# A change to a kernel

A Trainium2 kernel in raw Bass. Each change is traced through the code before it is run; then its result is given, and at the end why.

## The inputs

The reference program's inputs, by name, type and shape:

~~~text
x: float32 [1250, 512]
src: int32 [40000]
dst: int32 [40000]
edge_weight1: float32 [40000, 1]
L0_gnn_eps: float32 [4]
L0_gnn_We: float32 [4, 1, 512]
L0_gnn_be: float32 [4, 512]
L0_gnn_W1: float32 [4, 512, 512]
L0_gnn_b1: float32 [4, 512]
L0_gnn_gamma: float32 [4, 512]
L0_gnn_beta: float32 [4, 512]
L0_gnn_W2: float32 [4, 512, 512]
L0_gnn_b2: float32 [4, 512]
~~~

## The kernel

This version passes the check below. Parts that the changes do not touch are left out, as marked.

~~~python
import itertools
import numpy as np
import concourse.bass as bass
from concourse import mybir
from contextlib import ExitStack
def gnn_layers(nc, x_pad, src_t, src_late, dst_t, w_t, We, be, W1, W2, b2, vectors, eps, out):
    fp32 = mybir.dt.float32
    bf16 = mybir.dt.bfloat16
    fp32r = mybir.dt.float32r
    i32 = mybir.dt.int32
    u8 = mybir.dt.uint8
    fp16 = mybir.dt.float16
    ALU = mybir.AluOpType
    ACT = mybir.ActivationFunctionType
    P = 128
# ... lines 16 to 18 left out
    BLOCKS = x_pad.shape[0] // P
# ... lines 20 to 34 left out
    GUARD = 2 * P
# ... lines 36 to 57 left out
    LONG = 8
    LONG_A_STEP = STEP // LONG
    LONG_RUNS = LONG_A_STEP * len(SORTED)
# ... lines 61 to 67 left out
    KEY_BITS, NODE_SHIFT = 17, 6
    MOVES = 10
    KINDS = 3
    FIRST_RUNS, LATER_RUNS = slice(0, LONG_A_STEP), slice(LONG_A_STEP, LONG_RUNS)
    THREE_RUNS = slice(LONG_A_STEP, LONG_RUNS, 2)
    EXTRA_RUNS = slice(2 * LONG_A_STEP + 1, LONG_RUNS, LONG_A_STEP)
    TWO_RUNS = [slice(LONG_A_STEP + 1, LONG_A_STEP + 2), slice(LONG_A_STEP + 3, LONG_RUNS, LONG_A_STEP)]
    THIRDS = (LONG_RUNS - LONG_A_STEP) // 2
    EXTRAS = list(range(LONG_RUNS)[EXTRA_RUNS])
    FIRST_EXTRA = LONG - 3
    EXTRA_TILES = len(EXTRAS) + LONG_A_STEP
    EXTRAS_BEFORE = EXTRA_TILES - 2
    SOON_STAGED = 7
    LATER_EXTRAS, FIRST_EXTRAS = slice(0, len(EXTRAS)), slice(len(EXTRAS), EXTRA_TILES)
    EARLY_BELOW = 3 * P - MARGIN + 34
    LANES_OF = [(0, LONG_RUNS), (LONG_RUNS, 2 * LONG_RUNS), (3 * LONG_RUNS, 3 * LONG_RUNS + THIRDS)]
    REST_LANES = (2 * LONG_RUNS, 3 * LONG_RUNS)
    EARLY_LANES = (3 * LONG_RUNS + THIRDS, 3 * LONG_RUNS + THIRDS + LONG_A_STEP)
    REST_TILES = LONG - 2
    assert EARLY_LANES[1] == P
    def kind_from(pair):
        return P * NEAR_BLOCKS[2 * pair] - MARGIN
    near_ws = nc.dram_tensor("near_ws", (P + EXTRA_TILES, 2, P), fp32, kind="Internal").ap()
# ... lines 91 to 97 stand in the diff
        return 3 if run in range(LONG_RUNS)[THREE_RUNS] or run in EXTRAS else 2
    IN_WINDOW = [[0, 3, 1, 2], [4, 5, 6, 7], [2, 0, 3, 1], [4, 5, 6, 7]]
    IN_FIRST = [[(2, 3, 2, 3), (0, 1, 0, 1), (5, 4, 5, 4), (6, 7, 6, 7)]] * 2
    def first_quads():
        return [[(4 * q + win, PAIR * (q // 4) + LONG * (win // 2) + IN_FIRST[q // 4][q % 4][win], win)
                 for win in range(WINDOWS)] for q in range(QUADS)]
    def sorted_quads():
        return [[(4 * q + win, PAIR * (q // 4) + LONG * (win // 2) + IN_WINDOW[win][q % 4], win)
                 for win in range(WINDOWS)] for q in range(QUADS)]
    STEPS = [first_quads()] + [sorted_quads() for i in SORTED[1:]] + [FINAL]
    def is_near(i, tile):
        return i in SORTED and (tile % LONG < nears(LONG_A_STEP * i + tile // LONG)
                                or i == 0 and tile % LONG == FIRST_EXTRA)
    def is_early(i, tile):
        return i == 0 and 2 <= tile % LONG < 2 + EARLY_TILES
    NEAR_TILES = [(i, q, slot, tile) for i in SORTED for q in range(QUADS)
                  for slot, tile, _ in STEPS[i][q] if is_near(i, tile)]
    TILES_A_LAYER = len(NEAR_TILES)
    NEAR_NUMBER = {(i, tile): k for k, (i, q, slot, tile) in enumerate(NEAR_TILES)}
    def lane_of(k):
        i, _, _, tile = NEAR_TILES[k]
        run = LONG_A_STEP * i + tile // LONG
        if i == 0 and tile % LONG == FIRST_EXTRA:
            return P + len(EXTRAS) + run
        if tile % LONG == 2 and run in EXTRAS:
            return P + EXTRAS.index(run)
        return LANES_OF[tile % LONG][0] + (run if tile % LONG < 2 else (run - LONG_A_STEP) // 2)
    def pair_of(k):
        i, _, _, tile = NEAR_TILES[k]
        return 0 if i == 0 and tile % LONG == FIRST_EXTRA else tile % LONG + (i == 0)
    def near_through(i, q):
        return sum((j, p) <= (i, q) for j, p, _, _ in NEAR_TILES)
    LEAD = 4
    def made_at(l):
        places = {}
        for k, (i, q, _, tile) in enumerate(NEAR_TILES):
            soonest = 0 if l == 0 and i == 0 and tile % LONG == FIRST_EXTRA else -1
            places.setdefault(max(QUADS * i + q - LEAD, soonest), []).append(k)
        return places
    def matched_at(l):
        places = {}
        for place, tiles in made_at(l).items():
            places.setdefault(max(place - 2, 1 if l == 0 and place >= 0 else -1), []).extend(tiles)
# ... lines 141 to 146 stand in the diff
    EARLY_BLOCKS = ORDER[:WRITTEN[0]]
    assert sorted(EARLY_BLOCKS) == [0, 1, 2, 3, BLOCKS - 1]
    PLACES = [(part, b) for part in range(PARTS) for b in range(2)]
    IN_PARTS = [k for k, b in enumerate(ORDER) if b in NEAR_BLOCKS]
    PARTS_A_LAYER = len(IN_PARTS)
    def parts_done(k):
        return sum(m <= k for m in IN_PARTS)
    ONEHOTS = 10
    ELSEWHERE = [{tile for tile in range(STEP) if is_near(i, tile)} for i in range(BLOCKS)]
    ELSEWHERE[BLOCKS - 1] |= set(ROW_TILES)
    LANDINGS = [[[16 * sum(tile not in ELSEWHERE[i] for _, tile, _ in quad) for quad in STEPS[i]]
# ... lines 158 to 163 left out
    with ctx:
# ... lines 165 to 173 left out
        src_onehot = sb("src_onehot", [P, 2 * ONEHOTS, P], fp32r)
# ... lines 175 to 201 left out
        def of_runs(array, runs, times=1):
            some = array[:, runs, :].rearrange("p r j -> p j r")
            return some.unsqueeze(2).to_broadcast([P, LONG, times, some.shape[2]])
# ... lines 205 to 225 left out
        extra_src = sb("extra_src", [P, P], u8)
        extra_w = hT[:, 0, GUARD:GUARD + 2 * P].bitcast(fp32r).rearrange("p (v n) -> p v n", v=2)
        extra_key = sb("extra_key", [P, EXTRA_TILES], i32)
        extra_ints = sb("extra_ints", [P, 2, EXTRA_TILES], i32)
        extra_values = sb("extra_values", [P, 2, EXTRA_TILES])
        extra_edges = hT[:, 0, GUARD + 2 * P:GUARD + 2 * P + 2 * LONG * EXTRA_TILES].rearrange("p (e j v) -> p e j v", j=LONG, v=2)
        minus_place = sb("minus_place", [P, EXTRA_TILES, LONG])
# ... lines 233 to 245 left out
        local_all = sb("local_all", [P, T_PAD])
# ... lines 247 to 294 left out
        extra_ps = h_ps[:, 2, 0:2 * EXTRA_TILES].rearrange("p (e v) -> p e v", v=2)
        extra_turned_ps = h_ps[:, 0:2, :]
# ... lines 297 to 329 left out
        sort_pe = sem("sort_pe")
# ... lines 331 to 336 left out
        near_w_written = sem("near_w_written")
        w_rows = [sem(f"w_rows{k}") for k in range(ONEHOTS // 2)]
# ... lines 339 to 345 left out
        extra_kept = sem("extra_kept")
        extra_parted = sem("extra_parted")
        extra_split = sem("extra_split")
        extra_turned = sem("extra_turned")
        extra_hi_ready = sem("extra_hi_ready")
        extra_src_ready = sem("extra_src_ready")
        extra_w_ready = sem("extra_w_ready")
# ... lines 353 to 364 left out
        table_written = [sem(f"table_written{g}") for g in range(len(WRITTEN))]
# ... lines 366 to 420 left out
        def w_rows_count(l, k):
            uses = len(range(k % len(w_rows), TILES_A_LAYER, len(w_rows)))
# ... lines 423 to 429 left out
        def rest_of_last(l):
            return y_ps[TILES_A_LAYER % 2][:, 0:D // 2].rearrange("p (c n) -> p c n", n=P)
# ... lines 432 to 442 left out
        def group_of(k):
            return next(g for g, n in enumerate(WRITTEN) if k < n)
        def written_count(g, times):
            once = 16 * sum(len(real_rows(b)) for k, b in enumerate(ORDER) if group_of(k) == g)
            return times * once + (times - 1) * 16 * len(real_rows(ORDER[-1])) * (g == len(WRITTEN) - 1)
# ... lines 448 to 451 left out
        def spread_place(k):
            return SPREAD_AT[lane_of(k)]
        def spread_group(k):
            return next(g for g, group in enumerate(SPREAD) if any(a <= lane_of(k) < z for a, z in group))
# ... lines 456 to 460 left out
        turned_rows = by_turn(pair_ps[1], 0, 4), by_turn(y_ps[1], 2 * P, 2)
# ... lines 462 to 465 left out
        def placings(turned):
            first, last = turned
            early_lanes = slice(*EARLY_LANES)
            return [(THREE_RUNS, slice(3, 7), first[:, rest_lanes(THREE_RUNS), :]),
                    (THREE_RUNS, slice(7, 8), last[:, rest_lanes(THREE_RUNS), 0:1]),
                    (EXTRA_RUNS, slice(3, 7), first[:, rest_lanes(EXTRA_RUNS), :]),
                    (EXTRA_RUNS, slice(7, 8), last[:, rest_lanes(EXTRA_RUNS), 0:1]),
# ... lines 473 to 476 left out
                    (FIRST_RUNS, slice(2, 5), first[:, early_lanes, 0:3]),
                    (FIRST_RUNS, slice(6, 8), first[:, rest_lanes(FIRST_RUNS), 0:2])]
# ... lines 479 to 490 left out
        def lo_part(k, layer):
            b = ORDER[k]
            if b in NEAR_BLOCKS:
                at = b - NEAR_BLOCKS[0]
                nc.vector.wait_ge(hi_ready, PARTS_A_LAYER * layer + parts_done(k))
                nc.vector.tensor_tensor(table_parts[0:USED, 1, at, :], table_stage(b)[0:USED, :], table_parts[0:USED, 0, at, :],
                                        ALU.subtract).then_inc(lo_ready, 1)
# ... lines 498 to 500 left out
        def _(sp):
# ... lines 502 to 518 left out
            def load_We_rows(l):
                sp.wait_ge(We_parts_ready, l + 1)
                for part, We_part in enumerate((We_hi, We_lo)):
                    for p in range(USED, P):
                        sp.dma_start(table_parts[p:p + 1, part, :, :].bitcast(fp32),
                                     We_part[0:1, :].bitcast(fp32).unsqueeze(1).to_broadcast(
                                         [1, len(NEAR_BLOCKS), D])).then_inc(We_rows, 16)
            def load_w_rows(l, k):
                if k >= ONEHOTS:
                    sp.wait_ge(tile_gathered, TILES_A_LAYER * l + k + 1 - ONEHOTS)
                at = 2 * (k % ONEHOTS)
                if k >= len(w_rows):
                    sp.wait_ge(w_rows[k % len(w_rows)], w_rows_count(l, k - len(w_rows)))
                sp.dma_start(src_onehot[USED:P, at:at + 2, :].bitcast(fp32),
                             near_ws[lane_of(k), :, :].unsqueeze(1).to_broadcast(
                                 [RESERVED, 2, P])).then_inc(w_rows[k % len(w_rows)], 16)
# ... lines 535 to 555 left out
            load_W1(0)
            def spread_src(g):
                for a, z in SPREAD[g]:
                    at = SPREAD_AT[a]
                    sp.dma_start(src_bc[0:USED, at:at + z - a, :].rearrange("q b p -> q (b p)"),
                                 near_srcs[a:z, :].rearrange("(o b) p -> o (b p)", o=1).to_broadcast(
                                     [USED, (z - a) * P])).then_inc(src_spread[g], 16)
            sp.wait_ge(sort_act, NEAR_SRC_READY)
            sp.dma_start(near_srcs[0:P, :], near_src[:, :]).then_inc(near_src_written, 16)
            sp.wait_ge(near_src_written, 16)
            spread_src(0)
# ... lines 567 to 582 stand in the diff
                    sp.wait_ge(table_written[g], written_count(g, l + 1))
                sp.wait_ge(row_places_ready, 1)
                for k in range(ONEHOTS, TILES_A_LAYER):
                    load_w_rows(l, k)
                    if k - ONEHOTS < len(PIECES):
                        load_rows(*PIECES[k - ONEHOTS])
                for piece in PIECES[TILES_A_LAYER - ONEHOTS:]:
                    load_rows(*piece)
                for landed_rows in rows_landed:
                    sp.wait_ge(landed_rows, 16 * P * (l + 1))
                sp.wait_ge(quad_summed[7], BLOCKS * (l + 1))
# ... lines 594 to 609 left out
                else:
# ... lines 611 to 613 left out
                    sp.wait_ge(tile_gathered, TILES_A_LAYER * (l + 1))
                    for k in range(BLOCKS - 1):
                        sp.wait_ge(staged, BLOCKS * (l + 1) + k + 1)
                        write_block(k)
                        if k == 0:
                            for m in range(ONEHOTS):
                                load_w_rows(l + 1, m)
                        if k == WRITTEN[0]:
# ... lines 622 to 626 left out
            for g in range(len(WRITTEN)):
# ... lines 628 to 630 left out
        def _(pool):
# ... lines 632 to 653 left out
            def layer_begins(l):
                for g in range(len(WRITTEN)):
                    pool.wait_ge(table_written[g], written_count(g, l + 1))
                pool.wait_ge(x_updated, BLOCKS * l + 1)
            def gather_early(l):
# ... lines 659 to 661 left out
                pool.wait_ge(lo_ready, PARTS_A_LAYER * l + parts_done(WRITTEN[0] - 1))
                if l:
                    pool.wait_ge(x_updated, BLOCKS * (l - 1) + WRITTEN[0] + 1)
# ... lines 665 to 696 left out
        def _(act):
# ... lines 698 to 706 left out
            all_runs = slice(0, LONG_RUNS)
            nc.scalar.copy(lane_runs(weights, (0, 3 * LONG_RUNS), 3), of_runs(negw_runs, all_runs, 3))
            nc.scalar.copy(lane_runs(weights, LANES_OF[2]), of_runs(negw_runs, THREE_RUNS))
            nc.scalar.copy(lane_runs(weights, EARLY_LANES), of_runs(negw_runs, FIRST_RUNS)).then_inc(sort_act, 1)
# ... lines 711 to 735 left out
            for e in range(EXTRAS_BEFORE):
                make_extra_onehot(e)
                if e == EXTRAS_BEFORE - 2:
                    act.wait_ge(staged, WRITTEN[0])
                    hi_part(WRITTEN[0] - 1)
# ... lines 741 to 751 left out
            for k in range(WRITTEN[0], BLOCKS):
                act.wait_ge(staged, k + 1)
                hi_part(k)
            act.wait_ge(extra_summed, EXTRA_TILES)
            nc.scalar.copy(extra_key[:, :], extra_ps[:, :, 0])
            nc.scalar.copy(extra_values[:, 1, :], extra_ps[:, :, 1]).then_inc(extra_kept, 1)
            act.wait_ge(extra_turned, 1)
            nc.scalar.mul(extra_w[0:EXTRA_TILES, 0, :], extra_turned_ps[0:EXTRA_TILES, 1, :], -0.5).then_inc(extra_hi_ready, 1)
# ... lines 760 to 785 left out
            def make_tiles(l, place):
                for k in MADE[l].get(place, []):
                    i, q, slot, _ = NEAR_TILES[k]
                    if k == 0:
                        for g in range(len(WRITTEN)):
# ... lines 791 to 793 left out
                    act.wait_ge(tile_gathered, TILES_A_LAYER * l + k + 1)
# ... lines 795 to 943 left out
        def _(dve):
            done = [0]
            def then_wait(ins):
                done[0] += 1
                ins.then_inc(prep, 1)
                dve.wait_ge(prep, done[0])
# ... lines 950 to 962 left out
            then_wait(nc.vector.tensor_scalar(within[:, :], src_all[:, 0:SORTED_TILES], float(MARGIN), None, ALU.add))
            nc.vector.memset(near[:, :, :, :], 0.0)
            then_wait(nc.vector.tensor_scalar(within[:, :], within[:, :], P - 1, None, ALU.bitwise_and))
            within_runs = within[:, :].rearrange("p (r j) -> p r j", j=LONG)
            then_wait(nc.vector.tensor_scalar(chosen_any[:, :, :], within_runs, float(USED), None, ALU.is_lt))
            def match(c, runs, tiles, pair):
                some = near_from[:, runs, tiles]
                then_wait(nc.vector.scalar_tensor_tensor(some, sorted_src[:, runs, tiles], float(kind_from(pair)),
                                                         chosen_any[:, runs, tiles], ALU.is_ge, ALU.mult))
                return nc.vector.scalar_tensor_tensor(near[:, c, runs, tiles], sorted_src[:, runs, tiles],
                                                      float(kind_from(pair) + 2 * P), some, ALU.is_lt, ALU.mult)
            for c in range(KINDS):
                then_wait(match(c, THREE_RUNS if c == 2 else LATER_RUNS, slice(0, LONG - 1), c))
                if c == 2:
                    then_wait(match(c, EXTRA_RUNS, slice(0, LONG - 1), c))
                if c < 2:
                    then_wait(match(c, FIRST_RUNS, slice(c, LONG - 1 + c), c + 1))
            first_src = sorted_src[:, FIRST_RUNS, :]
            first_from = near_from[:, FIRST_RUNS, :]
            nc.vector.memset(near_first[:, :, :], 0.0)
            then_wait(nc.vector.scalar_tensor_tensor(first_from, first_src, float(EARLY_BELOW), chosen_any[:, FIRST_RUNS, :],
                                                     ALU.is_ge, ALU.mult))
            then_wait(nc.vector.scalar_tensor_tensor(near_first[:, :, 0:LONG - 1], first_src[:, :, 0:LONG - 1],
                                                     float(kind_from(0) + 2 * P), first_from[:, :, 0:LONG - 1], ALU.is_lt, ALU.mult))
            then_wait(nc.vector.tensor_scalar(first_from, first_src, float(P * (BLOCKS - 1) - MARGIN), None, ALU.is_ge))
            nc.vector.scalar_tensor_tensor(near[:, 2, FIRST_RUNS, :], first_src, float(EARLY_BELOW),
                                           first_from, ALU.is_lt, ALU.add).then_inc(sort_dve, 1)
            then_wait(nc.vector.tensor_scalar(minus_from[:, :], part[:, :], float(LONG_A_STEP), None, ALU.is_lt))
            for low, op in ((LANES_OF[1][0], ALU.is_ge), (LANES_OF[1][0], ALU.is_ge),
                            (LANES_OF[1][0] + LONG_A_STEP, ALU.is_lt), (LANES_OF[2][0], ALU.is_ge)):
                then_wait(nc.vector.scalar_tensor_tensor(minus_from[:, :], part[:, :], float(low), minus_from[:, :], op, ALU.add))
            then_wait(nc.vector.tensor_scalar(minus_from[:, :], minus_from[:, :], float(-2 * P), float(2 * P - kind_from(0)),
                                              ALU.mult, ALU.add))
            nc.vector.tensor_copy(src_fast[:, :], src_all[:, :]).then_inc(sort_dve, 1)
            dve.wait_ge(dst_loaded, 16)
            then_wait(nc.vector.tensor_scalar(row_all[:, :], dst_all[:, :], float(MARGIN), None, ALU.add))
            dve.sem_inc(row_ready, 1)
            then_wait(nc.vector.tensor_tensor(rest[:, :], row_all[:, :], starts[:, :], ALU.subtract))
            then_wait(nc.vector.tensor_scalar(local_all[:, :], rest[:, :], 0.0, None, ALU.is_lt))
            then_wait(nc.vector.scalar_tensor_tensor(rest[:, :], rest[:, :], float(PLACED - 1), local_all[:, :],
                                                     ALU.is_gt, ALU.add))
# ... lines 1004 to 1008 left out
            def local_of(a, z, run):
                return nc.vector.tensor_tensor(
                    local_all[:, a:z].rearrange("p (r k) -> p r k", k=run),
                    row_all[:, a:z].rearrange("p (r k) -> p r k", k=run), window_begins(a, z, run), ALU.subtract)
# ... lines 1013 to 1015 left out
            nc.vector.tensor_tensor(run_keys[:, :, :], sorted_rows, bases[:, :, 0:1].to_broadcast([P, LONG_RUNS, LONG]), ALU.subtract)
            nc.vector.tensor_tensor(moved[:, :, 0:LONG - 1], sorted_rows[:, :, 1:LONG],
                                    bases[:, :, 1:2].to_broadcast([P, LONG_RUNS, LONG - 1]), ALU.subtract)
# ... lines 1019 to 1023 left out
            last = nc.vector.scalar_tensor_tensor(fast_tiles(rest)[:, :, 1:LONG], moved[:, :, 0:LONG - 1], 0.0,
                                                  fast_tiles(rest)[:, :, 1:LONG], ALU.is_lt, ALU.add)
            then_wait(last)
            then_wait(nc.vector.scalar_tensor_tensor(rest[:, :], local_all[:, :], 0.0, rest[:, :], ALU.is_lt, ALU.add))
            nc.vector.scalar_tensor_tensor(rest[:, :], local_all[:, :], float(WIN - 1), rest[:, :],
                                           ALU.is_gt, ALU.add, accum_out=counts[:, 0:1])
            then_wait(nc.vector.tensor_copy(run_delta[:, :], base_ps[:, 0:SORTED_TILES:LONG]))
            nc.vector.tensor_tensor(run_delta[:, :], base_ps[:, 1:SORTED_TILES:LONG],
                                    run_delta[:, :], ALU.subtract)
            dve.wait_ge(sort_pe, BEFORE_COUNTED)
            all_runs = slice(0, LONG_RUNS)
            PARTED = [(0, all_runs, CHOSEN), (1, all_runs, CHOSEN), (2, LATER_RUNS, CHOSEN), (2, FIRST_RUNS, EARLY_CHOSEN)]
            for m, (c, runs, size) in enumerate(PARTED):
                last = nc.vector.scalar_tensor_tensor(chosen[c][:, runs, :], before_ps[c][:, runs, :], float(size),
                                                      near[:, c, runs, :], ALU.is_le, ALU.mult, accum_out=counts[:, 1 + m:2 + m])
            last = nc.vector.scalar_tensor_tensor(chosen_first[:, :, :], before_first_ps, float(CHOSEN), near_first[:, :, :],
                                                  ALU.is_le, ALU.mult, accum_out=counts[:, 1 + len(PARTED):2 + len(PARTED)])
            then_wait(last)
            dve.sem_inc(bad_counted, 1)
            nc.vector.tensor_tensor(minus_place[:, LATER_EXTRAS, :], before_ps[2][:, EXTRA_RUNS, :], chosen[2][:, EXTRA_RUNS, :],
                                    ALU.mult)
            then_wait(nc.vector.tensor_tensor(minus_place[:, FIRST_EXTRAS, :], before_first_ps, chosen_first[:, :, :], ALU.mult))
            nc.vector.tensor_scalar(minus_place[:, :, :], minus_place[:, :, :], -1.0, 1.0, ALU.mult, ALU.add)
            for c in range(KINDS):
                for part_c, runs, size in PARTED:
                    if part_c == c:
                        nc.vector.scalar_tensor_tensor(moved[:, runs, :], before_ps[c][:, runs, :], float(size),
                                                       edge_at[:, runs, :], ALU.min, ALU.subtract)
                        if c == 0:
                            last = nc.vector.tensor_scalar(before_any[:, runs, :], before_ps[c][:, runs, :], float(size), None,
                                                           ALU.min)
                        else:
                            last = nc.vector.scalar_tensor_tensor(before_any[:, runs, :], before_ps[c][:, runs, :], float(size),
                                                                  before_any[:, runs, :], ALU.min, ALU.add)
                then_wait(last)
                for runs, to in ([(all_runs, LANES_OF[c])] if c < 2 else [(THREE_RUNS, LANES_OF[2]), (FIRST_RUNS, EARLY_LANES)]):
                    last = nc.vector.scalar_tensor_tensor(moves[:, :, to[0]:to[1]].rearrange("p j r -> p r j"), moved[:, runs, :],
                                                          -1.0, chosen[c][:, runs, :], ALU.mult, ALU.mult)
                if c == 0:
                    last = nc.vector.tensor_tensor(chosen_any[:, :, :], chosen[0], chosen[1], ALU.add)
                then_wait(last)
            nc.vector.scalar_tensor_tensor(before_any[:, FIRST_RUNS, :], before_first_ps, float(CHOSEN),
                                           before_any[:, FIRST_RUNS, :], ALU.min, ALU.add)
            then_wait(nc.vector.tensor_tensor(chosen_any[:, :, :], chosen_any[:, :, :], chosen[2], ALU.add))
            then_wait(nc.vector.tensor_tensor(chosen_any[:, FIRST_RUNS, :], chosen_any[:, FIRST_RUNS, :], chosen_first[:, :, :],
                                              ALU.add))
            nc.vector.scalar_tensor_tensor(moves[:, :, REST_LANES[0]:REST_LANES[1]].rearrange("p j r -> p r j"),
                                           chosen_any[:, :, :], 0.0, before_any[:, :, :], ALU.is_equal, ALU.mult)
            then_wait(nc.vector.scalar_tensor_tensor(run_keys[:, :, :], sorted_src, float(1 << NODE_SHIFT), run_keys[:, :, :],
                                                     ALU.mult, ALU.add))
            nc.vector.tensor_copy(extra_edges[:, LATER_EXTRAS, :, 0], run_keys[:, EXTRA_RUNS, :])
            nc.vector.tensor_copy(extra_edges[:, FIRST_EXTRAS, :, 0], run_keys[:, FIRST_RUNS, :])
            nc.vector.tensor_copy(lane_runs(keys, (0, 3 * LONG_RUNS), 3), of_runs(run_keys, all_runs, 3))
            nc.vector.tensor_copy(lane_runs(keys, LANES_OF[2]), of_runs(run_keys, THREE_RUNS))
            nc.vector.tensor_copy(lane_runs(keys, EARLY_LANES), of_runs(run_keys, FIRST_RUNS)).then_inc(sort_dve, 1)
            def make_onehot(to, at, tiles):
                return nc.vector.tensor_tensor(
                    to, cols_ps[:, 0:WIN].unsqueeze(1).to_broadcast([P, tiles, WIN]),
                    local_all[:, at:at + tiles].unsqueeze(2).to_broadcast([P, tiles, WIN]), ALU.is_equal)
            def make_src_onehot(l, k):
                if k >= ONEHOTS:
                    dve.wait_ge(tile_gathered, TILES_A_LAYER * l + k + 1 - ONEHOTS)
# ... lines 1086 to 1088 left out
                at = 2 * (k % ONEHOTS)
                nodes = node_in_ps if k >= FIRST_MATCHED else node_in[:, :]
                nc.vector.tensor_tensor(
                    src_onehot[0:USED, at:at + 2, :], nodes[0:USED, :].unsqueeze(2).to_broadcast([USED, 2, P]),
# ... lines 1093 to 1098 left out
            then_wait(nc.vector.tensor_scalar(negw_all[:, :], w_all[:, :], -1.0, None, ALU.mult))
            dve.sem_inc(sort_dve, 1)
            nc.vector.tensor_copy(negw_fast[:, :], negw_all[:, :]).then_inc(sort_dve, 1)
            nc.vector.tensor_copy(extra_edges[:, LATER_EXTRAS, :, 1], fast_tiles(negw_all)[:, EXTRA_RUNS, :])
            nc.vector.tensor_copy(extra_edges[:, FIRST_EXTRAS, :, 1], fast_tiles(negw_all)[:, FIRST_RUNS, :])
            dve.wait_ge(bad_summed, 1)
            nc.vector.tensor_scalar(ok[:, 0:1], bad_ps[:, 0:1], 0.0, None, ALU.is_equal)
            for m, (c, runs, size) in enumerate(PARTED):
                of_kind = (THIRDS + len(EXTRAS) if (c, runs) == (2, LATER_RUNS) else len(range(LONG_RUNS)[runs])) * size
                nc.vector.tensor_scalar(ok[:, 1 + m:2 + m], bad_ps[:, 1 + m:2 + m], float(of_kind), None, ALU.is_equal)
            m = len(PARTED)
            last = nc.vector.tensor_scalar(ok[:, 1 + m:2 + m], bad_ps[:, 1 + m:2 + m], float(LONG_A_STEP * CHOSEN), None,
# ... lines 1111 to 1116 left out
            for g, at in enumerate(windows):
                last = nc.vector.tensor_scalar(place_in[at, :], part[at, :], float(-WIN * g), None, ALU.add)
            then_wait(last)
            nc.vector.scalar_tensor_tensor(mask[:, :], node[:, :], float(N), mask_lo[:, :], ALU.is_lt, ALU.mult)
            for g, at in enumerate(windows):
                pairs = 2 * len(SORTED)
                for a, z, begins in ((0, pairs, LONG_WINDOWS), (pairs, 2 * BLOCKS - 1, RUNS)):
                    nc.vector.tensor_scalar(target[at, a:z], base_ps[at, PAIR * a + begins[g]:PAIR * z:PAIR],
                                            place_in[at, 0:1], None, ALU.add)
                first = whole + SHORT_RUNS[g]
                last = nc.vector.tensor_scalar(target[at, 2 * BLOCKS - 1:2 * BLOCKS], base_ps[at, first:first + 1],
                                               place_in[at, 0:1], None, ALU.add)
            then_wait(last)
            then_wait(nc.vector.tensor_tensor(target[:, :], target[:, :], starts[:, 0:T_PAD:PAIR], ALU.subtract))
# ... lines 1131 to 1137 left out
            def keep_w(b):
                dve.wait_ge(w_placed, b + 1)
                return nc.vector.tensor_reduce(w_sum[:, b:b + 1], w_sum_ps, mybir.AxisListType.X, ALU.add)
            dve.sem_inc(negw_ready, 1)
            def move_lanes(k):
                shift = 1 << k
                end = LONG * P - shift
                then_wait(nc.vector.tensor_scalar(lane_mask[:, 0:end], lanes[:, 0, shift:shift + end],
                                                  shift << KEY_BITS, None, ALU.bitwise_and))
                then_wait(nc.vector.copy_predicated(
                    lanes[:, :, 0:end], lane_mask[:, 0:end].unsqueeze(1).to_broadcast([P, 2, end]),
                    lanes[:, :, shift:shift + end]))
            dve.wait_ge(sort_act, WEIGHTS_KEPT + 1)
            then_wait(nc.vector.scalar_tensor_tensor(lanes[:, 0, :], lane_moves[:, :], KEY_BITS, lane_keys[:, :],
                                                     ALU.logical_shift_left, ALU.bitwise_or))
            dve.wait_ge(be_loaded, 16)
            def stage_block(k):
                b = ORDER[k]
                dve.wait_ge(x_loaded[b // 2], 16)
                nc.vector.tensor_tensor(table_stage(b), x_now[:, b, :], be_bc[:, :], ALU.add).then_inc(staged, 1)
# ... lines 1158 to 1161 left out
            nc.vector.tensor_scalar(lane_ints[:, 0, :], lanes[:, 0, 0:REST_TILES * P], NODE_SHIFT,
                                    (1 << KEY_BITS - NODE_SHIFT) - 1, ALU.logical_shift_right,
                                    ALU.bitwise_and).then_inc(sort_dve, 1)
            nc.vector.tensor_scalar(lane_ints[:, 1, :], lanes[:, 0, 0:REST_TILES * P], (1 << NODE_SHIFT) - 1, None,
                                    ALU.bitwise_and).then_inc(sort_dve, 1)
            lo_part(WRITTEN[0] - 1, 0)
# ... lines 1168 to 1170 left out
            nc.vector.scalar_tensor_tensor(near_w[:, 1, :], lanes[:, 1, 0:P].bitcast(fp32), -0.5,
                                           near_w[:, 0, :], ALU.mult, ALU.subtract).then_inc(sort_dve, 1)
            dve.wait_ge(We_hi_ready, 1)
            nc.vector.tensor_tensor(We_lo[0:1, :], We_bc[0:1, :], We_hi[0:1, :], ALU.subtract).then_inc(We_parts_ready, 1)
            dve.wait_ge(row_numbers_loaded, 16 * C * len(ROW_TILES))
            places = hT[0:len(ROW_TILES), :, ROW_GUARD:ROW_GUARD + ROW_PIECE].bitcast(i32)
            nc.vector.tensor_scalar(places, places, float(ROW_BYTES), None, ALU.mult).then_inc(row_places_ready, 1)
            dve.wait_ge(staged, BLOCKS)
            dve.wait_ge(We_ready, 1)
            dve.sem_inc(params_free, 3)
            dve.wait_ge(sort_pe, LAST_TURNED)
            local_runs = fast_tiles(local_all)
            for runs, tiles, values in placings(turned_rows):
# ... lines 1184 to 1208 stand in the diff
                    [P, some.shape[1], some.shape[2]]), ALU.subtract)
            beyond(LATER_RUNS, slice(4, LONG))
            for tiles in (slice(1, 2), slice(3, 5), slice(7, 8)):
# ... lines 1212 to 1217 stand in the diff
                    then_wait(nc.vector.tensor_copy(w_parts_cur[:, :, k], left))
                    if k < 2:
                        then_wait(nc.vector.tensor_tensor(w_rest[:, :], left, w_parts_cur[:, :, k], ALU.subtract))
                        left = w_rest[:, :]
            def messages(q, l, i):
                if all(is_near(i, tile) for _, tile, _ in STEPS[i][q]):
                    dve.sem_inc(v_ready[q], 1)
                    return
                dve.wait_ge(landed[q], landed_count(q, l, i))
                for slot, tile, _ in STEPS[i][q]:
                    if is_near(i, tile):
# ... lines 1229 to 1235 left out
                    last = nc.vector.scalar_tensor_tensor(rows[:, slot, :], We_ps[:, :], negw_fast[:, t:t + 1], row,
                                                          ALU.mult, ALU.max)
                last.then_inc(v_ready[q], 1)
            def finish_u(n, weight, ready):
                dve.wait_ge(u_scaled, n + 1)
                return nc.vector.scalar_tensor_tensor(u[:, :], We_ps[:, :], weight, u[:, :],
                                                      ALU.mult, ALU.add).then_inc(ready, 1)
# ... lines 1243 to 1256 left out
            def negate_gamma(l):
                dve.wait_ge(vectors_loaded, VECTORS * (l + 1))
                nc.vector.tensor_scalar(minus_gamma[:, :], vec[:, 1, :], -1.0, None, ALU.mult).then_inc(minus_gamma_ready, 1)
            def bn_scales(l, g):
# ... lines 1261 to 1265 left out
                nc.vector.tensor_tensor(minus_scale[:, f], rstd[:, f], minus_gamma[:, f], ALU.mult).then_inc(bn_chain, 1)
                nc.vector.tensor_tensor(bn_scale[:, f], rstd[:, f], vec[:, 1, f], ALU.mult).then_inc(scale_ready, 1)
                dve.wait_ge(bn_chain, 2 * (len(GROUPS) * l + g) + 2)
                for c in range(C)[f]:
                    last = nc.vector.scalar_tensor_tensor(bn_bias[:, c:c + 1], mv[:, c:c + 1, 0],
                                                          minus_scale[:, c:c + 1], vec[:, 2, c:c + 1],
                                                          ALU.mult, ALU.add)
# ... lines 1273 to 1308 left out
            dve.wait_ge(cleared, 1)
            dve.wait_ge(flag_ready, 1)
            slow = dve.value_load(flag[0:1, 0:1], min_val=0, max_val=1)
            def layer_begins(l):
                dve.wait_ge(x_updated, BLOCKS * l + 1)
                dve.wait_ge(We_ready, l + 1)
                dve.wait_ge(consts_ready, l + 1)
            def edges(l):
                if l == 0:
                    for k in MATCHED[l][-1]:
                        make_src_onehot(l, k)
# ... lines 1320 to 1325 stand in the diff
                for c in range(C):
                    if c < C - 1:
                        dve.wait_ge(h_part_summed, (C - 1) * l + c + 1)
                    else:
                        dve.wait_ge(h_summed, BLOCKS * l + BLOCKS + 1)
                    nc.vector.tensor_scalar(
                        hT[:, c, GUARD - MARGIN + (BLOCKS - 1) * P:GUARD - MARGIN + BLOCKS * P], last_h(c),
                        vec[:, 0, c:c + 1], None, ALU.add).then_inc(h_part_copied if c < C - 1 else h_copied, 1)
                    if c < C - 1:
                        dve.wait_ge(h_part_copied, (C - 1) * l + c + 1)
                    else:
                        dve.wait_ge(h_copied, BLOCKS * l + BLOCKS + 1)
                    nc.vector.bn_stats(stats[:, c, BLOCKS + 1, :],
                                       hT[:, c, GUARD - MARGIN + (BLOCKS - 1) * P:GUARD + N]).then_inc(stats_done, 1)
                    for g, f in enumerate(GROUPS[:-1]):
                        if c == f.stop:
                            bn_scales(l, g)
                    mean_and_variance(l, c)
                bn_scales(l, len(GROUPS) - 1)
            def slow_edges(l):
                sums = rows[:, SLOW_SUMS:SLOW_SUMS + BLOCKS, :]
# ... lines 1347 to 1352 stand in the diff
                    dve.sem_inc(quad_summed[q], BLOCKS)
                dve.sem_inc(v_ready[7], BLOCKS)
                for g in range(len(WRITTEN)):
                    dve.wait_ge(table_written[g], written_count(g, l + 1))
                nc.vector.memset(sums, 0.0).then_inc(slow_cleared, 1)
                dve.wait_ge(slow_cleared, l + 1)
                with dve.Fori(0, T) as t:
                    k0 = (2 + BLOCKS) * (T * l + t)
                    dve.wait_ge(slow_landed, 16 * (T * l + t + 1))
                    nc.vector.scalar_tensor_tensor(rows[:, 0, :], We_ps[:, :], negw_one[:, 0:1], rows[:, 0, :],
                                                   ALU.mult, ALU.max).then_inc(slow_chain, 1)
                    dve.wait_ge(slow_chain, k0 + 1)
                    nc.vector.scalar_tensor_tensor(rows[:, 1, :], We_ps[:, :], negw_one[:, 0:1], rows[:, 0, :],
                                                   ALU.mult, ALU.subtract).then_inc(slow_chain, 1)
                    for b in range(BLOCKS):
                        m = BLOCKS * (T * l + t) + b
                        dve.wait_ge(slow_chain, k0 + 2 + b)
                        nc.vector.tensor_scalar(onehot_block, cols[:, 0:P], float(P * b), row_one[:, 0:1],
                                                ALU.add, ALU.is_equal).then_inc(slow_onehot, 1)
                        dve.wait_ge(slow_summed, m + 1)
                        nc.vector.tensor_tensor(sums[:, b, :], sums[:, b, :], y_ps[0][:, :],
                                                ALU.subtract).then_inc(slow_chain, 1)
                    dve.wait_ge(slow_chain, k0 + 2 + BLOCKS)
                    dve.sem_inc(slow_done, 1)
                with dve.Fori(0, BLOCKS) as i:
# ... lines 1378 to 1380 left out
                    nc.vector.tensor_tensor(
                        u[:, :], rows[:, bass.ds(SLOW_SUMS + i, 1), :].rearrange("p o d -> p (o d)"), u[:, :],
                        ALU.add).then_inc(u_ready, 1)
# ... lines 1384 to 1392 left out
            def dense(l):
                dve.wait_ge(added_loaded, ADDED * (l + 1))
                def add_b2(k, b):
                    dve.wait_ge(y_summed, BLOCKS * l + k + 1)
                    nc.vector.tensor_tensor(y_stage(b), y_ps[k % 3][:, :], b2_bc[:, :], ALU.add).then_inc(y_added, 1)
                    dve.wait_ge(y_added, BLOCKS * l + k + 1)
                def add_b2_half(b, h):
# ... lines 1400 to 1402 left out
                    nc.vector.tensor_tensor(y_stage(b)[:, HALVES[h]], y_half(h), b2_bc[:, HALVES[h]],
                                            ALU.add).then_inc(added, 1)
                    dve.wait_ge(added, count)
                if l == L - 1:
                    def ln_second(k, b):
# ... lines 1408 to 1410 left out
                        nc.vector.tensor_scalar(y_stage(b), table_stage(b), ln_mv[:, b, 0:1], ln_rstd[:, b:b + 1],
                                                ALU.subtract, ALU.mult).then_inc(ln_ready, 1)
                    for k, b in enumerate(ORDER):
# ... lines 1414 to 1419 left out
                        nc.vector.scalar_tensor_tensor(table_stage(b), y_stage(b), 0.0, x_now[:, b, :],
                                                       ALU.max, ALU.add).then_inc(ln_chain, 1)
# ... lines 1422 to 1428 left out
                else:
                    for k, b in enumerate(ORDER):
                        if k < BLOCKS - 1:
                            add_b2(k, b)
                            if k == 0:
                                dve.wait_ge(tile_gathered, TILES_A_LAYER * (l + 1))
                            nc.vector.scalar_tensor_tensor(table_stage(b), y_stage(b), 0.0, be_bc[:, :],
                                                           ALU.max, ALU.add).then_inc(staged, 1)
# ... lines 1437 to 1439 left out
                            if k == LAG:
                                dve.wait_ge(We_hi_ready, l + 2)
                                nc.vector.tensor_tensor(We_lo[0:1, :], We_bc[0:1, :], We_hi[0:1, :],
                                                        ALU.subtract).then_inc(We_parts_ready, 1)
                        else:
                            for h, f in enumerate(HALVES):
                                add_b2_half(b, h)
                                nc.vector.scalar_tensor_tensor(
                                    table_stage(b)[:, f], y_stage(b)[:, f], 0.0, be_bc[:, f],
                                    ALU.max, ALU.add).then_inc(staged if h else half_staged, 1)
                        if k:
                            lo_part(k - 1, l + 1)
                    lo_part(BLOCKS - 1, l + 1)
# ... lines 1453 to 1465 left out
        def _(pe):
# ... lines 1467 to 1517 left out
            pe.wait_ge(sort_act, VALUES_READY)
            turn_values(pair_ps[1], values[1], 0, 4)
            turn_values(y_ps[0], values[2], 0, 4)
            turn_last(turned_uT, 0, values[2])
            pe.wait_ge(sort_act, SRC_FAST_READY)
            turn_last(y_ps[1], 2 * P, values[1]).then_inc(sort_pe, 1)
            for e in range(EXTRAS_BEFORE, EXTRA_TILES):
                sum_extra(e)
            pe.wait_ge(extra_split, 1)
            for v in range(2):
                last = nc.tensor.matmul(extra_turned_ps[0:EXTRA_TILES, v, :], extra_values[:, v, :], ident[:, :],
# ... lines 1529 to 1534 stand in the diff
                    pe.wait_ge(w_sum_ready, b)
                    pe.wait_ge(w_copied, 2 * b)
                    pe.wait_ge(h_copied, b)
                for h in range(2):
                    pe.wait_ge(w_onehot_ready[h], b + 1)
                    tiles, firsts, lasts = tiles_of(
                        [[t for t in quad if not is_near(b, t[1])] for quad in STEPS[b]], h)
                    for t in tiles:
                        _, tile, win = t
                        j = tile - h * PAIR
# ... lines 1545 to 1557 left out
            def sum_quad(q, l, i):
# ... lines 1559 to 1561 left out
                if any(is_near(i, tile) for _, tile, _ in quad):
                    pe.wait_ge(tile_ready, TILES_A_LAYER * l + near_through(i, q))
# ... lines 1564 to 1600 left out
            def gather_tiles(l, place):
                for k in MADE[l].get(place, []):
                    pe.wait_ge(src_onehot_ready, TILES_A_LAYER * l + k + 1)
# ... lines 1604 to 1609 left out
                    if k > 1:
                        pe.wait_ge(tile_ready, TILES_A_LAYER * l + k - 1)
                    for part, b in PLACES:
                        last = nc.tensor.matmul(y_ps[k % 2][:, :], src_onehot[:, 2 * (k % ONEHOTS) + b, :],
# ... lines 1614 to 1683 left out
            def edges(l):
# ... lines 1685 to 1687 left out
                idle_products(y_ps[1 - TILES_A_LAYER % 2][:, :], GAP)
# ... lines 1689 to 1735 left out
    P, STEP, MARGIN = 128, 32, 16
# ... lines 1737 to 1741 left out
    def padded(a, size, fill, before=0):
# ... lines 1743 to 1771 left out
~~~

## The check

Each version is built for the chip and then run in the instruction-level simulator with its race detector on. The run must end, and the outputs must be finite and agree with the reference within bounds. A version can fail by a data race, a semaphore race, a deadlock, NaN or inf, wrong values, a read of memory that it has not written, or a refusal by the build. The simulator fills memory that was never written with NaN and refuses most reads of bytes that still belong to an earlier tile.

## Change 1, to the kernel above

~~~diff
--- before.py
+++ after.py
@@ -91,7 +91,8 @@
     near_srcs = nc.dram_tensor("near_srcs", (P + EXTRA_TILES, P), u8, kind="Internal").ap()
     SOON = 2 * LONG_A_STEP
     SPREAD = ([(a, a + SOON) for a, _ in LANES_OF[0:2]],
-              [(a + SOON, z) for a, z in LANES_OF[0:2]] + [LANES_OF[2], (P, P + EXTRA_TILES)])
+              [(a + SOON, z) for a, z in LANES_OF[0:2]] + [LANES_OF[2]],
+              [(P, P + EXTRA_TILES)])
     SPREAD_AT = {lane: at for at, lane in enumerate(lane for group in SPREAD for a, z in group for lane in range(a, z))}
     LONG_WINDOWS = [0, 1, LONG, LONG + 1]
     def nears(run):
@@ -141,6 +142,7 @@
         return places
     MADE = [made_at(l) for l in range(L)]
     MATCHED = [matched_at(l) for l in range(L)]
+    EXTRA_AT = next(k for k in range(TILES_A_LAYER) if lane_of(k) >= P)
     FIRST_MATCHED = max(len(matched[-1]) for matched in MATCHED)
     ORDER = [BLOCKS - 1] + list(range(BLOCKS - 1))
     WRITTEN = [5, BLOCKS]
@@ -567,16 +569,20 @@
             load_We_rows(0)
             sp.wait_ge(sort_dve, NEAR_W_READY)
             sp.dma_start(near_ws[0:P, :, :], near_w[:, :, :].bitcast(fp32)).then_inc(near_w_written, 16)
+            sp.wait_ge(near_w_written, 16)
+            for k in range(EXTRA_AT):
+                load_w_rows(0, k)
             sp.wait_ge(extra_src_ready, 1)
             sp.dma_start(near_srcs[P:P + EXTRA_TILES, :], extra_src[0:EXTRA_TILES, :]).then_inc(near_src_written, 16)
             sp.wait_ge(extra_w_ready, 1)
             sp.dma_start(near_ws[P:P + EXTRA_TILES, :, :],
                          extra_w[0:EXTRA_TILES, :, :].bitcast(fp32)).then_inc(near_w_written, 16)
             sp.wait_ge(near_src_written, 32)
+            spread_src(2)
+            sp.wait_ge(near_w_written, 32)
+            for k in range(EXTRA_AT, ONEHOTS):
+                load_w_rows(0, k)
             spread_src(1)
-            sp.wait_ge(near_w_written, 32)
-            for k in range(ONEHOTS):
-                load_w_rows(0, k)
             for l in range(L):
                 sp.wait_ge(params_free, 3 * l + 3)
                 for g in range(len(WRITTEN)):
@@ -1184,25 +1190,6 @@
                 nc.vector.tensor_copy(local_runs[:, runs, tiles], values)
             for c, (a, z) in enumerate(LANES_OF):
                 nc.vector.tensor_copy(local_runs[:, THREE_RUNS if c == 2 else all_runs, c:c + 1], turned_rows[0][:, a:z, 0:1])
-            for k in range(WRITTEN[0], BLOCKS):
-                lo_part(k, 0)
-            dve.wait_ge(extra_kept, 1)
-            nc.vector.tensor_scalar(extra_ints[:, 0, :], extra_key[:, :], NODE_SHIFT,
-                                    (1 << KEY_BITS - NODE_SHIFT) - 1, ALU.logical_shift_right, ALU.bitwise_and)
-            nc.vector.tensor_scalar(extra_ints[:, 1, :], extra_key[:, :], (1 << NODE_SHIFT) - 1, None,
-                                    ALU.bitwise_and).then_inc(extra_parted, 1)
-            dve.wait_ge(extra_parted, 1)
-            nc.vector.tensor_scalar(extra_values[:, 0, LATER_EXTRAS], extra_ints[:, 0, LATER_EXTRAS], float(-kind_from(2)), None,
-                                    ALU.add)
-            nc.vector.tensor_scalar(extra_values[:, 0, FIRST_EXTRAS], extra_ints[:, 0, FIRST_EXTRAS], float(-kind_from(0)), None,
-                                    ALU.add).then_inc(extra_split, 1)
-            dve.wait_ge(extra_hi_ready, 1)
-            nc.vector.tensor_copy(extra_src[0:EXTRA_TILES, :], extra_turned_ps[0:EXTRA_TILES, 0, :]).then_inc(extra_src_ready, 1)
-            nc.vector.scalar_tensor_tensor(extra_w[0:EXTRA_TILES, 1, :], extra_turned_ps[0:EXTRA_TILES, 1, :], -0.5,
-                                           extra_w[0:EXTRA_TILES, 0, :], ALU.mult, ALU.subtract).then_inc(extra_w_ready, 1)
-            nc.vector.tensor_copy(local_runs[:, EXTRA_RUNS, 2:3], extra_ints[:, 1, LATER_EXTRAS].unsqueeze(2))
-            then_wait(nc.vector.tensor_copy(local_runs[:, FIRST_RUNS, FIRST_EXTRA:FIRST_EXTRA + 1],
-                                            extra_ints[:, 1, FIRST_EXTRAS].unsqueeze(2)))
             def beyond(runs, tiles):
                 some = local_runs[:, runs, tiles]
                 return nc.vector.tensor_tensor(some, some, run_delta[:, runs].unsqueeze(2).to_broadcast(
@@ -1212,6 +1199,26 @@
                 last = beyond(FIRST_RUNS, tiles)
             then_wait(last)
             dve.sem_inc(sort_dve, 1)
+            def finish_near():
+                for k in range(WRITTEN[0], BLOCKS):
+                    lo_part(k, 0)
+                dve.wait_ge(extra_kept, 1)
+                nc.vector.tensor_scalar(extra_ints[:, 0, :], extra_key[:, :], NODE_SHIFT,
+                                        (1 << KEY_BITS - NODE_SHIFT) - 1, ALU.logical_shift_right, ALU.bitwise_and)
+                nc.vector.tensor_scalar(extra_ints[:, 1, :], extra_key[:, :], (1 << NODE_SHIFT) - 1, None,
+                                        ALU.bitwise_and).then_inc(extra_parted, 1)
+                dve.wait_ge(extra_parted, 1)
+                nc.vector.tensor_scalar(extra_values[:, 0, LATER_EXTRAS], extra_ints[:, 0, LATER_EXTRAS], float(-kind_from(2)), None,
+                                        ALU.add)
+                nc.vector.tensor_scalar(extra_values[:, 0, FIRST_EXTRAS], extra_ints[:, 0, FIRST_EXTRAS], float(-kind_from(0)), None,
+                                        ALU.add).then_inc(extra_split, 1)
+                dve.wait_ge(extra_hi_ready, 1)
+                nc.vector.tensor_copy(extra_src[0:EXTRA_TILES, :], extra_turned_ps[0:EXTRA_TILES, 0, :]).then_inc(extra_src_ready, 1)
+                nc.vector.scalar_tensor_tensor(extra_w[0:EXTRA_TILES, 1, :], extra_turned_ps[0:EXTRA_TILES, 1, :], -0.5,
+                                               extra_w[0:EXTRA_TILES, 0, :], ALU.mult, ALU.subtract).then_inc(extra_w_ready, 1)
+                nc.vector.tensor_copy(local_runs[:, EXTRA_RUNS, 2:3], extra_ints[:, 1, LATER_EXTRAS].unsqueeze(2))
+                then_wait(nc.vector.tensor_copy(local_runs[:, FIRST_RUNS, FIRST_EXTRA:FIRST_EXTRA + 1],
+                                                extra_ints[:, 1, FIRST_EXTRAS].unsqueeze(2)))
             def split_w(b):
                 left = negw_fast[:, STEP * b:STEP * (b + 1)]
                 for k in range(3):
@@ -1320,6 +1327,8 @@
                     dve.wait_ge(sort_act, NEGW_FAST_READY)
                     w_onehots(0)
                 make_place(0)
+                if l == 0:
+                    finish_near()
                 for i in range(BLOCKS):
                     edge_step(l, i)
                 dve.wait_ge(vectors_loaded, VECTORS * (l + 1))
@@ -1347,6 +1356,7 @@
                 if l == 0:
                     for k in MATCHED[l][-1]:
                         make_src_onehot(l, k)
+                    finish_near()
                 dve.sem_inc(tile_gathered, TILES_A_LAYER)
                 dve.wait_ge(lo_ready, PARTS_A_LAYER * (l + 1))
                 for q in (0, 1, 2, 6, 7):
@@ -1529,6 +1539,7 @@
                                         start=True, stop=True, is_transpose=True)
             last.then_inc(extra_turned, 1)
             pe.wait_ge(sort_dve, ROWS_PLACED)
+            pe.wait_ge(extra_w_ready, 1)
             pe.wait_ge(sort_act, NEGW_FAST_READY)
             def sum_w(b):
                 if b:
~~~

### Trace

1. Inventory of the hunks, in order.
   - `SPREAD` grows from two groups to three. Lanes `(P, P + EXTRA_TILES)` become group 2, which touches `src_bc` offsets and `src_spread`.
   - `EXTRA_AT` is new.
   - SP writes `near_ws[0:P]`, loads w rows below `EXTRA_AT`, then handles the extras, spread 2, the other w rows and spread 1.
   - The DVE extras block, with `lo_part` for k from 5, leaves its old place and becomes `finish_near()`.
   - The fast path calls it after `w_onehots(0)` and `make_place(0)`. The slow path calls it after its source one-hots.
   - PE gains `pe.wait_ge(extra_w_ready, 1)` before `sum_w`.

2. Sizes. `assert EARLY_LANES[1] == P` gives 3R + (R-4)/2 + 4 = 128, so R = 36 when `LONG_A_STEP` is 32/8 = 4. `EXTRAS` is 9, 13, ..., 33, seven runs. `EXTRA_TILES` is 11 and `FIRST_EXTRA` is 5. `SOON` is 8, so group 0 holds lanes 0..7 and 36..43.

3. Which tiles does DVE match before `finish_near`? Taking two near tiles for each first run (part of `nears` is left out), the `IN_FIRST` walk for i = 0 gives:
   - q1: tiles 0, 1, 8, 9 are k 0..3
   - q2: tiles 5, 13 are k 4, 5
   - q5: tiles 16, 17, 24, 25 are k 6..9
   - q6: tiles 21, 29 are k 10, 11

   In `made_at(0)`, k 0..3 land at place -1, k 4, 5 at place 0, k 6..9 at 1 and k 10, 11 at 2. `matched_at(0)` keeps only k 0..3 at -1; the others up to k 11 go to place 1. Lanes of k 0..3 are 0, 1, 36, 37, all in group 0, whose spread precedes every extras wait. A cycle through `src_spread` in the first matches does not exist. `EXTRA_AT` is 4.

4. Can SP wait for something DVE has yet to release? SP waits `near_w_written` 16, loads k 0..3 (no wait, since k < 5), then waits `extra_src_ready`. DVE reaches that increment in `finish_near` after k 0..3, which need group 0 only. SP then does spread 2, waits `near_w_written` 32, and loads k 4..9. For k = 5 it waits on `w_rows[0]` for the count of k = 0, which was already issued. `tile_gathered` is not awaited below 10. Spread 1 follows unconditionally. The third tile at i = 1 of the runs with three near tiles uses `LANES_OF[2]`, group 1, and DVE meets it only in the edge steps. The order is acyclic.

5. Are the DRAM counts sound? `near_w_written` is waited at 16 before the second DMA is issued, then at 32. `near_src_written` was already waited at 16 and is waited at 32. No wait can be met by a mixture of two transfers. The Trainium skill's DMA page says only the full 16 means the data landed, and both waits use full counts. Rows for k 4 and 5 come from `near_ws[P...]` after 32.

6. Are the `src_bc` positions still consistent? `SPREAD_AT` numbers lanes by flattening `SPREAD`. The lane order is unchanged, so offsets 0..15, then the rest of group 1, then the extras stay as before. `spread_group` searches `SPREAD` and can return 2. The creation of `src_spread` is left out, so its length is not visible.

7. PE before `finish_near`. PE stops at `pe.wait_ge(extra_split, 1)`. Does DVE need later PE work before it increments `extra_split`? The visible DVE waits are `cleared`, `flag_ready`, `x_updated`, `We_ready`, `consts_ready` and `NEGW_FAST_READY`. `We_ready` 1 was already awaited before the placings. `keep_w` waits on `w_placed`, and its call site is left out. `sum_w(0)` waits for `w_onehot_ready`, so PE consumes what `w_onehots(0)` produces. No printed line shows DVE waiting on `sum_w(0)` before `finish_near`.

8. ACT before `finish_near`. ACT waits `extra_turned`, which needs `extra_split`. DVE now waits `NEGW_FAST_READY` earlier than it gives `extra_split`. If that increment stood after ACT's `extra_turned` wait, a cycle would close. The ACT increments of `sort_act` around the extras are left out. `sum_w` filters out near tiles, and `extra_values[:, 1, :]` feeds the transpose, so extra weights need not enter `negw_fast` after the turn. Neither fact places the increment. The same openness holds for `consts_ready` and `flag_ready`. This remains the main hazard, with no printed line that proves it.

9. Do `w_onehots(0)` or `make_place(0)` read `local_all` columns too early? `finish_near` writes tile 5 of the first runs and tile 2 of the extra runs. The `beyond` slices for the first runs are 1, 3:5 and 7; for later runs they start at 4. They never touch those columns, so swapping the order of writes changes nothing. Tile 5 of step 0 still holds an earlier value, not unwritten bytes. PE drops near tiles in `sum_w`, so a stale one-hot there is unused. The final write carries `then_wait`, and `edge_step(0, 0)` comes after it.

10. `h_ps` reuse. Formerly `ROWS_PLACED` implied that DVE had finished reading `extra_turned_ps`. Now it comes before that read. The new `pe.wait_ge(extra_w_ready, 1)` sits before `sum_w`; `extra_w_ready` is attached to the last DVE read of that PSUM, and its neighbour `tensor_copy` read finishes ahead of it on the same engine. ACT's read is covered by `extra_hi_ready`, which DVE awaited.

11. `extra_w` and `extra_edges` lie in `hT`. Block 0's sums need tiles k 4 and 5, whose w rows follow `near_w_written` 32. An early overwrite of `extra_w` before SP has read it would have to bypass that chain. PE's own wait for those rows is in left-out lines.

12. The moved `lo_part` for k 5 and up. Its input `table_stage` could be overwritten by gathers. `gather_early` waits only for `parts_done(WRITTEN[0] - 1)`, which is `lo_part(4)`, left in place. For later layers the last `lo_part` comes after staging, so gathers need a `lo_ready` wait of their own; that wait for the bulk gathers is left out. The slow path waits for the full `lo_ready`, and `finish_near` precedes that wait, so it can be met.

13. Early w rows write `src_onehot[USED:P]` before the extras are summed. Whether extra one-hots share those slots is left out. `src_onehot` is an allocation of its own, and no printed alias covers it.

14. Weighing. No printed line yields a certain failure. The riskiest new access is PE's reuse of `h_ps` after the moved DVE reads, closed by `pe.wait_ge(extra_w_ready, 1)`. The remaining danger is a cycle through ACT or PE before `finish_near`. The forecast is a pass, with deadlock as the likeliest alternative.

Verdict before the run: it passes the check (chance of passing: 64 in 100).

### Result

The version failed with a data race.

~~~text
RaceCondition: Single-core race (core 0)
READ(local_all) without proper synchronization with prior op WRITE(local_all) which is DVE instruction #153, but this READ is only synchronized with DVE instructions through #149.
Prior Instruction I-12902 : DVE TensorCopy wait:S[sort_pe]>=11 out=[dt.float32@local_all_set+35:[[320, 128], [16, 16], [1, 4]]] in=[dt.float32@pair_ps1_set+76:[[512, 128], [2, 16], [128, 4]]] 
Current Instruction I-12915 : DVE TensorTensor out=[dt.float32@local_all_set+36:[[320, 128], [8, 32], [1, 4]]] in=[dt.float32@local_all_set+36:[[320, 128], [8, 32], [1, 4]], dt.float32@run_delta_set+4:[[36, 128], [1, 32], [0, 4]]] op=AluOpType.subtract 
~~~

## Trying a fix

The prior write, I-12902 (#153), is the first placing: `local_all` offset 35 is run 4, tile 3, and 16 strided runs by four tiles are `THREE_RUNS`, `slice(3, 7)`. The current read, I-12915, starts at 36: `beyond(LATER_RUNS, slice(4, LONG))`, sharing tiles 4 to 6. The removed block's waits, ending in `then_wait`, stood between them; step 9 overlooked that. The last placing copy must therefore signal, and DVE must wait, before `beyond`; one wait there covers all the placings.

The moved `then_wait` is a second slip. `finish_near` is traced in `edges` and `slow_edges`, so `done[0]` counts both, while a run likely takes one branch and increments `prep` once; the path traced later would wait for ever. It needs a fixed count, here `extra_parted` 2.

~~~diff
--- before.py
+++ after.py
@@ -1190,5 +1190,6 @@
                 nc.vector.tensor_copy(local_runs[:, runs, tiles], values)
             for c, (a, z) in enumerate(LANES_OF):
-                nc.vector.tensor_copy(local_runs[:, THREE_RUNS if c == 2 else all_runs, c:c + 1], turned_rows[0][:, a:z, 0:1])
+                last = nc.vector.tensor_copy(local_runs[:, THREE_RUNS if c == 2 else all_runs, c:c + 1], turned_rows[0][:, a:z, 0:1])
+            then_wait(last)
             def beyond(runs, tiles):
                 some = local_runs[:, runs, tiles]
@@ -1218,6 +1219,7 @@
                                                extra_w[0:EXTRA_TILES, 0, :], ALU.mult, ALU.subtract).then_inc(extra_w_ready, 1)
                 nc.vector.tensor_copy(local_runs[:, EXTRA_RUNS, 2:3], extra_ints[:, 1, LATER_EXTRAS].unsqueeze(2))
-                then_wait(nc.vector.tensor_copy(local_runs[:, FIRST_RUNS, FIRST_EXTRA:FIRST_EXTRA + 1],
-                                                extra_ints[:, 1, FIRST_EXTRAS].unsqueeze(2)))
+                nc.vector.tensor_copy(local_runs[:, FIRST_RUNS, FIRST_EXTRA:FIRST_EXTRA + 1],
+                                      extra_ints[:, 1, FIRST_EXTRAS].unsqueeze(2)).then_inc(extra_parted, 1)
+                dve.wait_ge(extra_parted, 2)
             def split_w(b):
                 left = negw_fast[:, STEP * b:STEP * (b + 1)]
~~~

The wait after the last placing copy orders every placing write before the `beyond` reads. The second increment of `extra_parted` follows DVE's wait for the first, and its count is the same on either branch. No space is added. What may still show is a fault the race hid: a cycle through ACT or PE before `finish_near`, or a left-out reader of `local_all`. That leaves a pass likely but not sure. Chance of passing: 72 in 100.

The patched version passed the check.

The pass confirms the first hunk's place: the placings are ordered before `beyond`, which cures the race, though the patched version was not run on a chip. The `extra_parted` hunk adds no order beyond the `then_wait` that it replaces. "the path traced later would wait for ever" rests on left-out lines that choose the branch; no run tested that hunk alone, so it is not proven.

## Why change 1 failed

The rule behind the message: a DVE read needs a wait or an explicit drain that covers the earlier DVE write of the same bytes. Before the change, `dve.wait_ge(extra_parted, 1)` on a later DVE operation protected these lines.

Chip harm is unclear and not run. The Trainium skill's VectorE page says DRAIN does not make such a read safe, but also measured that one intervening DVE operation removes the staleness; several copies lie between the pair.

The trace in hindsight. Step 9 went wrong. It visited the columns of `beyond`, but compared them only with the extras' columns, tile 5 and tile 2, never with those that the placings write, and concluded that "swapping the order of writes changes nothing". It assumed that the moved block gave `beyond` nothing except data. The printed placing `(THREE_RUNS, slice(3, 7), ...)` against `slice(4, LONG)` showed the overlap before the run, and the placing copies have no `then_inc`.

Step 1 listed the block as moved without listing the waits that left with it. Step 14 then said that no printed line yields a certain failure, which is false, called PE's reuse of `h_ps` the riskiest new access, and ranked deadlock as the main alternative. The patched version ran to the end without a deadlock, but it also replaced the moved `then_wait` that might have caused one.

Step 3 also said that part of `nears` is left out, but its header in the diff and its `return` line in the kernel are the whole function, and they give two near tiles for each first run. The counts of step 2 and the early matches of step 3, k 0 to 3, hold.

To carry over. When a block moves away from between DVE writes and a DVE read of the same tensor, check whether one of its semaphore waits was what ordered them, even if the block's own data is unrelated to that read.
